# A change to a kernel

A Trainium2 kernel in Tile. Each change is traced through the code before it is run; then its result is given, and at the end why.

## The inputs

From the reference program:

~~~python
kernel_name = 'mk_prb_d2_jaxref_r4_b881b1'
~~~

The reference program's inputs, by name, type and shape:

~~~text
L0_attn_x: float32 [2, 2048, 256]
L0_attn_W_in: float32 [768, 256]
L0_attn_W_out: float32 [256, 256]
L0_attn_W_g1: float32 [128, 256]
L0_attn_W_g2: float32 [256, 128]
L0_attn_ln_w: float32 [256]
L0_ffn_weight: float32 [256, 256]
L0_ffn_bias: float32 [256]
L1_attn_Wq: float32 [256, 256]
L1_attn_bq: float32 [256]
L1_attn_Wk: float32 [256, 256]
L1_attn_bk: float32 [256]
L1_attn_Wv: float32 [256, 256]
L1_attn_bv: float32 [256]
L1_attn_Wf: float32 [256, 256]
L1_attn_bf: float32 [256]
L1_ffn_gate_W: float32 [8, 256]
L1_ffn_W_gate: float32 [8, 1024, 256]
L1_ffn_W_up: float32 [8, 1024, 256]
L1_ffn_W_down: float32 [8, 256, 1024]
~~~

## The kernel

This version passes the check below. Parts that the changes do not touch are left out, as marked.

~~~python
import math
from collections import deque
from contextlib import ExitStack
from functools import partial
from types import SimpleNamespace
import numpy as np
import concourse.bass as bass
import concourse.tile as tile
from concourse import bass_isa, mybir
from concourse._compat import with_exitstack
F32 = mybir.dt.float32
BF16 = mybir.dt.bfloat16
# ... lines 13 to 17 left out
P = 128
B, N, E = 2, 2048, 256
NT = B * N // P
TPB = N // P
ST = 512
NSTRIP = B * N // ST
# ... lines 24 to 26 left out
H1, HD, HR = 16, 16, 32
NG = H1 // 4
CENTER = N // 2
NEG_INF = -1.0e9
NE, FF = 8, 1024
NFC = FF // P
BS = 256
NBLK = (2 * B * N + NE * (BS - 1)) // BS
SPARE = B * N
RW = E + NE + 1
# ... lines 37 to 42 left out
KR = HD + 4
VC = HD + 1
VW = H1 * VC + HR - VC
class LayerNorm:
    def __init__(self, nc, pool, expo, name=""):
        self.nc, self.pool, self.expo, self.name = nc, pool, expo, name
        self.mv = self.tile("mv", [P, 4, 2])
    def tile(self, name, shape):
        name = f"ln_{name}{self.name}"
        return self.pool.tile(shape, F32, tag=name, name=name)
# ... lines 53 to 59 left out
    def apply(self, dst, src, eps=LN_EPS):
# ... lines 61 to 64 left out
        nc.gpsimd.tensor_tensor(rstd, ve, self.expo, ALU.pow)
# ... lines 66 to 70 left out
def layernorm(nc, pool, dst, src, eps, expo):
    norm = LayerNorm(nc, pool, expo)
    norm.see(src, 0)
    norm.apply(dst, src, eps)
def mx_dequantised(nc, pool, src, outs=1):
# ... lines 76 to 84 left out
    scale = pool.tile([P, nb], F32, tag="mx_scale", name="mx_scale")
    nc.vector.tensor_scalar(scale, amax, 1.0 / 7.5, 1e-30, ALU.mult, ALU.max)
    rscale = pool.tile([P, nb], F32, tag="mx_rscale", name="mx_rscale")
    nc.vector.reciprocal(rscale, scale)
    nscale = pool.tile([P, nb], F32, tag="mx_nscale", name="mx_nscale")
    nc.vector.tensor_scalar(nscale, scale, -1.0, None, ALU.mult)
    v = work("v")
    nc.vector.tensor_tensor(
        blocks(v), blocks(x), rscale.unsqueeze(2).to_broadcast([P, nb, 32]), ALU.mult
# ... lines 94 to 107 left out
    nc.gpsimd.tensor_tensor(
        blocks(v), blocks(nr), nscale.unsqueeze(2).to_broadcast([P, nb, 32]), ALU.mult
# ... lines 110 to 112 left out
def two_layers(ctx: ExitStack, tc: tile.TileContext, a: dict, out: bass.AP):
    nc = tc.nc
    const = ctx.enter_context(tc.tile_pool(name="const", bufs=1))
    def load(name, shape, view=None, eng=None, dt=F32):
        t = const.tile(shape, dt, tag=name, name=name)
        (eng or nc.sync).dma_start(out=t, in_=view if view is not None else a[name])
        return t
    c = SimpleNamespace()
    c.ident = load("ident", [P, P])
    c.expo = const.tile([P, 4], F32, tag="expo", name="expo")
    nc.vector.memset(c.expo, -0.5)
    c.ones_row = const.tile([1, P], F32, tag="ones_row", name="ones_row")
# ... lines 125 to 131 stand in the diff
    c.normed = dram.tile([B * N, E], F32, tag="normed", name="normed")
    c.normed_v = c.normed.rearrange("(t p) e -> p t e", p=P)
    c.qk = dram.tile([2, 2, P, B * N], F32, tag="qk", name="qk")
    c.v = dram.tile([B * N, VW], F32, tag="v", name="v")
    c.x_in = a["x"].rearrange("b n e -> (b n) e").rearrange("(t p) e -> p t e", p=P)
    c.out_v = out[0 : B * N, :].rearrange("(t p) e -> p t e", p=P)
    usual_way(tc, a, out, c)
    general = nc.values_load(c.general[0:1, 0:1], min_val=0, max_val=1)
    with tc.If(general > 0):
        general_way(tc, a, out, c)
@with_exitstack
def usual_way(ctx, tc, a, out, c):
    nc = tc.nc
    keep = ctx.enter_context(tc.tile_pool(name="keep", bufs=1))
    acc = keep.tile([P, NT, E], F32, tag="acc", name="acc")
    la = keep.tile([P, NT, NE], F32, tag="la", name="la")
# ... lines 148 to 159 stand in the diff
    layer1_experts(tc, a, out, c, routing)
@with_exitstack
def general_way(ctx, tc, a, out, c):
    nc = tc.nc
    keep = ctx.enter_context(tc.tile_pool(name="gkeep", bufs=1))
    acc = keep.tile([P, NT, E], F32, tag="acc", name="acc")
    xn2T = keep.tile([P, 2, B * N], F32, tag="xn2T", name="xn2T")
# ... lines 167 to 192 stand in the diff
            pool.tile([P, N], F32, tag=f"{name}{g}", name=f"{name}{g}") for name in ("q", "k")
        ]
        for j, name in enumerate(("brows_q", "brows_k")):
            for h in range(4):
                at = h * HR + HD
                self.nc.sync.dma_start(
                    out=self.heads[g][j][at : at + KR - HD, :], in_=self.a[name][g * 4 + h]
                )
    def load(self, b, g):
        tokens = slice(b * N, (b + 1) * N)
        for h in range(4):
            row = (g * 4 + h) * HD
            for j in range(2):
                self.nc.sync.dma_start(
                    out=self.heads[g][j][h * HR : h * HR + HD, :],
                    in_=self.c.qk[j, row // P, row % P : row % P + HD, tokens],
                )
    def load_values(self, b, g, va):
        self.nc.sync.dma_start(
            out=va,
            in_=self.c.v[b * N : (b + 1) * N, g * 4 * VC : g * 4 * VC + 3 * VC + HR].rearrange(
                "(t p) d -> p t d", p=P
# ... lines 215 to 230 stand in the diff
        self.w = [
            load(name, [P, 2, E], a[name].rearrange("(c p) o -> p c o", p=P))
            for name in ("cwq", "cwk")
        ]
        self.wv = load("wvg", [P, 2, E + NE], a["wvg"].rearrange("(c p) o -> p c o", p=P))
        self.bias = [columns("bq"), columns("bk")]
        nc.vector.tensor_scalar(self.bias[0], self.bias[0], HD**-0.5, None, ALU.mult)
# ... lines 238 to 246 stand in the diff
    def queries_keys(self, s, xT, pool, psum, mm):
        nc, c = self.nc, self.c
        tokens = slice(s * ST, (s + 1) * ST)
        squares = []
        for j in range(2):
            for g in range(2):
                ps = psum.tile([P, ST], F32, tag="mm", name="qk_ps")
                for e in range(2):
                    mm(
                        ps, lhsT=self.w[j][:, e, g * P : (g + 1) * P], rhs=xT[:, e, :],
                        start=e == 0, stop=e == 1,
                    )
                qk = pool.tile([P, ST], F32, tag="qk", name="qk")
                nc.scalar.activation(
                    qk, ps, AF.Identity, bias=self.bias[j][:, g : g + 1],
                    scale=1.0 if j else HD**-0.5,
# ... lines 263 to 268 left out
    def greatest(self, s, squares, psum, mm):
# ... lines 270 to 274 left out
        self.nc.vector.tensor_reduce(self.norms[:, 0, s : s + 1], ps, AX.X, ALU.max)
    def values(self, s, xT, psum, mm):
        nc, c = self.nc, self.c
        for n in range(4):
            ps = psum.tile([P, E + NE], F32, tag="mm", name="vg_ps")
            for e in range(2):
                mm(
                    ps, lhsT=xT[:, e, n * P : (n + 1) * P], rhs=self.wv[:, e, :],
                    start=e == 0, stop=e == 1,
                )
            nc.scalar.copy(
                self.by_head[:, n, :, 0:HD], ps[:, 0:E].rearrange("p (h d) -> p h d", d=HD)
            )
            nc.vector.tensor_scalar(
                self.la[:, 4 * s + n, :], ps[:, E : E + NE], -20.0, None, ALU.mult
            )
        nc.sync.dma_start(
# ... lines 292 to 298 stand in the diff
    p1 = ctx.enter_context(tc.tile_pool(name="l0p1", bufs=1))
    p2 = ctx.enter_context(tc.tile_pool(name="l0p2", bufs=2))
    ps_m = ctx.enter_context(tc.tile_pool(name="l0ps_m", bufs=6, space=PSUM))
    ps_s = ctx.enter_context(tc.tile_pool(name="l0ps_s", bufs=2, space=PSUM))
    def mm(*args, **kwargs):
        tc.keep_in_program_order(nc.tensor.matmul(*args, **kwargs))
    def load_x(s):
        ts = slice(4 * s, 4 * s + 4)
        nc.sync.dma_start(out=acc[:, ts, :], in_=c.x_in[:, ts, :])
    def load(name, shape, view, eng):
        t = w.tile(shape, F32, tag=name, name=name)
        eng.dma_start(out=t, in_=view)
# ... lines 311 to 328 stand in the diff
            ps = ps_m.tile([P, 4, P], F32, tag="mm", name="tr")
            for n in range(4):
                tc.keep_in_program_order(
                    nc.tensor.transpose(ps[:, n, :], parts[n][:, e * P : (e + 1) * P], ident)
                )
            flat = ps.rearrange("p c t -> p (c t)")
            if scale is not None:
                nc.scalar.mul(dst[:, e, :], flat, scale[:, e : e + 1])
            else:
                nc.scalar.copy(dst[:, e, :], flat)
    def tiles(t):
# ... lines 340 to 346 left out
    def quantised_weight():
        wd = mx_dequantised(nc, p1, wq_nat, 2)
        for e in range(2):
            ps = ps_m.tile([P, 2, P], F32, tag="mm", name="wtr")
            for o in range(2):
                tc.keep_in_program_order(
                    nc.tensor.transpose(ps[:, o, :], wd[:, o, e * P : (e + 1) * P], ident)
                )
            nc.scalar.copy(wdT[:, e, :], ps.rearrange("p o k -> p (o k)"))
    class Strip:
        def __init__(self, s):
            self.s = s
            self.ts = slice(4 * s, 4 * s + 4)
            self.x = acc[:, self.ts, :]
            self.first = s % (NSTRIP // B) == 0
            self.last = (s + 1) % (NSTRIP // B) == 0
        def norm_x(self):
            self.xn = p2.tile([P, 4, E], F32, tag="xn", name="xn", bufs=1)
            norm = LayerNorm(nc, p2, expo, "x")
            norm.see(self.x, 0)
            norm.apply(self.xn, self.x)
            nc.gpsimd.tensor_tensor(
                self.x, self.x, ffnb.unsqueeze(1).to_broadcast([P, 4, E]), ALU.add
# ... lines 370 to 373 left out
        def values_gates(self):
# ... lines 375 to 377 left out
            for n in range(4):
# ... lines 379 to 386 left out
                if n % 2:
                    part = self.soft[:, n - 1 : n + 1, :]
                    nc.scalar.activation(part, self.logit[:, n - 1 : n + 1, :], AF.Exp, scale=-1.0)
                    nc.scalar.activation(part, part, AF.Ln, bias=1.0)
        def quantise(self):
# ... lines 392 to 394 left out
        def queries(self):
# ... lines 396 to 409 left out
            for h, (ps, ls) in enumerate(found):
                cs = ps_m.tile([P, 4, P], F32, tag="mm", name="c_ps")
                for n in range(4):
                    mm(
                        cs[:, n, :], lhsT=self.soft[:, n, h * P : (h + 1) * P], rhs=sums[:, 0, :],
                        start=True, stop=True,
                    )
                nc.scalar.activation(
                    spans[:, self.s, h, :, :],
# ... lines 419 to 427 left out
        def keys(self):
            self.kt = p2.tile([P, 4, E], F32, tag="kt", name="kt", bufs=1)
            for n2 in range(2):
                ps = ps_m.tile([P, 2, E], F32, tag="mm", name="k_ps")
                for n in range(2):
                    mm(
                        ps[:, n, :], lhsT=sums[:, 1, :], rhs=self.soft[:, 2 * n2 + n, :],
                        start=True, stop=True,
                    )
                part = self.kt[:, 2 * n2 : 2 * n2 + 2, :]
                nc.vector.tensor_tensor(
                    part, ps, self.logit[:, 2 * n2 : 2 * n2 + 2, :], ALU.subtract
                )
                nc.scalar.activation(part, part, AF.Exp)
        def gates(self):
# ... lines 443 to 448 left out
        def gates_end(self):
            self.gate = p2.tile([P, 4, E], F32, tag="gate", name="gate", bufs=1)
            for n2 in range(2):
                ps = ps_m.tile([P, 2, E], F32, tag="mm", name="g_ps")
                for n in range(2):
                    t = slice((2 * n2 + n) * P, (2 * n2 + n + 1) * P)
                    mm(ps[:, n, :], lhsT=self.g1T[:, t], rhs=wg2T, start=True, stop=True)
                part = self.gate[:, 2 * n2 : 2 * n2 + 2, :]
                nc.scalar.activation(part, ps, AF.Exp, scale=-1.0)
                nc.scalar.activation(part, part, AF.Ln, bias=1.0)
                nc.scalar.activation(part, part, AF.Exp, scale=-1.0)
        def quantised_columns(self):
            self.xdT = p2.tile([P, 2, ST], F32, tag="xdT", name="xdT", bufs=1)
            transposed(self.xdT, [self.xd[n // 2][:, n % 2, :] for n in range(4)])
        def key_columns(self):
            self.k = p2.tile([P, HG, ST], F32, tag="k", name="k", bufs=1)
            for h in range(HG):
                ps = ps_m.tile([P, 4, P], F32, tag="mm", name="k_tr")
                for n in range(4):
                    tc.keep_in_program_order(
                        nc.tensor.transpose(ps[:, n, :], self.kt[:, n, h * P : (h + 1) * P], ident)
                    )
                nc.vector.tensor_copy(self.k[:, h, :], ps.rearrange("p n t -> p (n t)"))
        def weights(self):
            k, q = self.k, self.q
            self.attn = attns[self.s % 2]
            for h in range(HG):
                ps = ps_m.tile([P, 4, P], F32, tag="mm", name="a_ps")
                for n in range(4):
                    left, right = (
                        slice(n * P + i * 64, n * P + (i + 1) * 64) for i in range(2)
# ... lines 480 to 488 left out
                for i in range(2):
                    at = slice(i * 64, (i + 1) * 64)
                    nc.vector.tensor_tensor(
                        self.attn[at, 4 * h : 4 * h + 4, i * 64 :], ps[at, :, i * 64 :],
                        upto[at, i * 64 :].unsqueeze(1).to_broadcast([64, 4, P - i * 64]),
# ... lines 494 to 496 left out
            self.norm = LayerNorm(nc, p2, expo, "o")
        def chunk(self, n):
# ... lines 499 to 502 left out
            for h in range(HG):
                hs = slice(h * P, (h + 1) * P)
# ... lines 505 to 513 left out
            if not (self.last and n == 3):
                ds_ps = ps_s.tile([P, HG, P], F32, tag="sm", name="ds_ps")
                for h in range(HG):
                    hs = slice(h * P, (h + 1) * P)
# ... lines 518 to 521 left out
                after = spans[:, s, :, n + 1, 0] if n < 3 else spans[:, s + 1, :, 0, 0]
                to_next = p2.tile([P, HG], F32, tag="to_next", name="to_next")
                nc.vector.tensor_tensor(to_next, spans[:, s, :, n, 1], after, ALU.mult)
# ... lines 525 to 538 left out
        def columns_o(self):
            self.onT = p2.tile([P, 2, ST], F32, tag="onT", name="onT", bufs=1)
            transposed(self.onT, tiles(self.og), lnw)
        def sum_up(self):
            self.norm = LayerNorm(nc, p2, expo, "2")
            for n2 in range(2):
                ps = ps_m.tile([P, 2, E], F32, tag="mm", name="y_ps")
                for n in range(2):
                    t = slice((2 * n2 + n) * P, (2 * n2 + n + 1) * P)
# ... lines 548 to 552 left out
                    for e in range(2):
                        mm(
                            ps[:, n, :], lhsT=self.onT[:, e, t], rhs=woutT[:, e, :],
                            start=False, stop=e == 1,
                        )
                part = self.x[:, 2 * n2 : 2 * n2 + 2, :]
                nc.vector.tensor_tensor(part, part, ps, ALU.add)
                self.norm.see(part, 2 * n2)
        def norm_2(self):
            self.xn2 = p2.tile([P, 4, E], F32, tag="og", name="xn2", bufs=1)
            self.norm.apply(self.xn2, self.x)
            nc.sync.dma_start(out=c.normed_v[:, self.ts, :], in_=self.xn2)
        def columns_2(self):
            self.xT = p2.tile([P, 2, ST], F32, tag="xn2T", name="xn2T", bufs=1)
            transposed(self.xT, tiles(self.xn2))
        def queries_keys(self):
            self.squares = projections.queries_keys(self.s, self.xT, p2, ps_m, mm)
        def values(self):
            projections.values(self.s, self.xT, ps_m, mm)
        def greatest(self):
            projections.greatest(self.s, self.squares, ps_m, mm)
    state = None
    nc.scalar.preload_act_table_set("natural_log_exp_and_others")
    strips = [Strip(s) for s in range(NSTRIP)]
# ... lines 577 to 587 stand in the diff
        after = strips[s + 1] if s + 1 < NSTRIP else None
        later = strips[s + 2] if s + 2 < NSTRIP else None
        before = strips[s - 1] if s else None
        now.weights()
        if after:
            after.values_gates()
            after.quantise()
        now.chunk(0)
        now.chunk(1)
        if after:
            after.queries()
        now.chunk(2)
        now.chunk(3)
# ... lines 601 to 606 stand in the diff
        if after:
            after.keys()
        now.sum_up()
        now.norm_2()
        if before:
            before.values()
        if after:
            after.key_columns()
            after.quantised_columns()
            after.gates()
        if later:
            later.columns_x()
        if after:
            after.gates_end()
# ... lines 621 to 637 stand in the diff
    ps_a = ctx.enter_context(tc.tile_pool(name="l0ps_a", bufs=2, space=PSUM))
    ps_m = ctx.enter_context(tc.tile_pool(name="l0ps_m", bufs=2, space=PSUM))
    ps_s = ctx.enter_context(tc.tile_pool(name="l0ps_s", bufs=2, space=PSUM))
    def load_x(s):
        nc.sync.dma_start(out=acc[:, 4 * s : 4 * s + 4, :], in_=x_in[:, 4 * s : 4 * s + 4, :])
    def load(name, shape, view, eng, dt=F32):
        t = w.tile(shape, dt, tag=name, name=name)
        eng.dma_start(out=t, in_=view)
        return t
    load_x(0)
    winT = load("winT", [P, 2, 3 * E], a["winT"].rearrange("(c p) o -> p c o", p=P), nc.scalar)
    wq_nat = load("ffnw", [P, 2, E], a["ffnw"].rearrange("(c p) k -> p c k", p=P), nc.sync)
    wg1T = load("wg1T", [P, 2, P], a["wg1T"].rearrange("(c p) o -> p c o", p=P), nc.scalar)
    wg2T = load("wg2T", [P, E], a["wg2T"], nc.scalar)
    woutT = load("woutT", [P, 2, E], a["woutT"].rearrange("(c p) o -> p c o", p=P), nc.scalar)
# ... lines 653 to 658 stand in the diff
            for c in range(4):
                nc.tensor.transpose(ps[:, c, :], src[:, c, e * P : (e + 1) * P], ident)
            flat = ps.rearrange("p c t -> p (c t)")
            if scale is not None:
                nc.vector.tensor_scalar(dst[:, e, :], flat, scale[:, e : e + 1], None, ALU.mult)
            else:
                nc.scalar.copy(dst[:, e, :], flat)
    wd = mx_dequantised(nc, p1, wq_nat)
    wdT = w.tile([P, 2, E], F32, tag="wdT", name="wdT")
    for e in range(2):
        ps = ps_m.tile([P, 2, P], F32, tag="mm", name="wtr")
        for o in range(2):
            nc.tensor.transpose(ps[:, o, :], wd[:, o, e * P : (e + 1) * P], ident)
        nc.scalar.copy(wdT[:, e, :], ps.rearrange("p o k -> p (o k)"))
    for s in range(1, NSTRIP):
        load_x(s)
    state = None
    for s in range(NSTRIP):
        x = acc[:, 4 * s : 4 * s + 4, :]
        xn = p2.tile([P, 4, E], F32, tag="xn", name="xn", bufs=1)
        layernorm(nc, p2, xn, x, LN_EPS, expo)
# ... lines 680 to 736 left out
        def products(ql, kl, level):
# ... lines 738 to 744 left out
            nc.vector.copy_predicated(
                attn, lvl[:, level : level + 1, :].to_broadcast([P, HG * 4, P]), ps
            )
        products(q, k, 0)
        for level in range(LEVELS + 1):
# ... lines 750 to 762 left out
            nc.gpsimd.tensor_tensor(
                rb[:, :, 0, :], rb[:, :, 0, :],
                fb[:, :, 1, hb - 1 : hb].to_broadcast([P, nb, hb]), ALU.mult,
            )
            nc.vector.tensor_tensor(
                fb[:, :, 1, :], fb[:, :, 1, :],
                fb[:, :, 0, hb - 1 : hb].to_broadcast([P, nb, hb]), ALU.mult,
            )
        og = p2.tile([P, 4, E], F32, tag="og", name="og", bufs=1)
        for c in range(4):
            cs = slice(c * P, (c + 1) * P)
            if s % (NSTRIP // B) == 0 and c == 0:
# ... lines 775 to 777 left out
            for h in range(HG):
                hs = slice(h * P, (h + 1) * P)
# ... lines 780 to 789 left out
            if c == 3 and (s + 1) % (NSTRIP // B) == 0:
                continue
            kt_ps = ps_s.tile([P, HG, P], F32, tag="sm", name="kt_ps")
            for h in range(HG):
                nc.tensor.transpose(kt_ps[:, h, :], kr[:, h, cs], ident)
# ... lines 795 to 809 left out
        layernorm(nc, p2, og, og, LN_EPS, expo)
        onT = p2.tile([P, 2, ST], F32, tag="onT", name="onT", bufs=1)
        transposed(onT, og, lnw)
        for c2 in range(2):
            ps = ps_m.tile([P, 2, E], F32, tag="mm", name="y_ps")
            for c in range(2):
                ct = c2 * 2 + c
                ts = slice(ct * P, (ct + 1) * P)
                for e in range(2):
                    nc.tensor.matmul(
                        ps[:, c, :], lhsT=onT[:, e, ts], rhs=woutT[:, e, :],
# ... lines 821 to 826 left out
                nc.tensor.matmul(ps[:, c, :], lhsT=ones_row, rhs=ffnb, start=False, stop=True)
            t0 = 4 * s + 2 * c2
            nc.vector.tensor_tensor(
                acc[:, t0 : t0 + 2, :], x[:, 2 * c2 : 2 * c2 + 2, :], ps, ALU.add
            )
        xn2 = p2.tile([P, 4, E], F32, tag="xn2", name="xn2", bufs=1)
        layernorm(nc, p2, xn2, acc[:, 4 * s : 4 * s + 4, :], LN_EPS, expo)
        nc.sync.dma_start(out=normed_v[:, 4 * s : 4 * s + 4, :], in_=xn2)
# ... lines 835 to 837 left out
        for c in range(4):
            for e in range(2):
                nc.tensor.matmul(
                    lg_ps[:, c, :], lhsT=xT[:, e, c * P : (c + 1) * P], rhs=gwT[:, e, :],
                    start=e == 0, stop=e == 1,
                )
        nc.scalar.mul(la[:, 4 * s : 4 * s + 4, :], lg_ps, -20.0)
class Sinkhorn:
    def __init__(self, nc, pool, psum, la, ones_mat):
        self.nc, self.pool, self.psum, self.la, self.ones_mat = nc, pool, psum, la, ones_mat
        self.done = 0
        self.csum = None
    def exp(self):
        ex = self.pool.tile([P, NT, NE], F32, tag="sk_ex", name="sk_ex")
        self.nc.scalar.activation(ex, self.la, AF.Exp)
        return ex
    def take(self, t, axis):
        t = t.unsqueeze(axis).to_broadcast([P, NT, NE])
        self.nc.vector.tensor_tensor(self.la, self.la, t, ALU.subtract)
    def rows(self):
        nc, pool, la, exp, take = self.nc, self.pool, self.la, self.exp, self.take
        if self.done == SINKHORN_ITERS:
            return
        first = self.done == 0
        if first:
            rmax = pool.tile([P, NT], F32, tag="sk_r", name="sk_r")
            nc.vector.tensor_reduce(rmax, la, AX.X, ALU.max)
            take(rmax, 2)
        ex = exp()
        rsum = pool.tile([P, NT], F32, tag="sk_r", name="sk_r")
        nc.vector.tensor_reduce(rsum, ex, AX.X, ALU.add)
        rlog = pool.tile([P, NT], F32, tag="sk_r", name="sk_r")
        nc.scalar.activation(rlog, rsum, AF.Ln)
        take(rlog, 2)
        if first:
            cmax = pool.tile([P, NE], F32, tag="sk_c", name="sk_c")
            nc.vector.tensor_reduce(cmax, la.rearrange("p t e -> p e t"), AX.X, ALU.max)
            gmax = pool.tile([P, NE], F32, tag="sk_c", name="sk_c")
            nc.gpsimd.partition_all_reduce(gmax, cmax, P, bass_isa.ReduceOp.max)
            take(gmax, 1)
        ex = exp()
        self.csum = pool.tile([P, NE], F32, tag="sk_c", name="sk_c")
        nc.vector.tensor_reduce(self.csum, ex.rearrange("p t e -> p e t"), AX.X, ALU.add)
# ... lines 881 to 892 left out
def general_attention(ctx, tc, a, acc, xn2T, la, c, routing):
    nc = tc.nc
    ident, ones_row, ones_mat = c.ident, c.ones_row, c.ones_mat
    w = ctx.enter_context(tc.tile_pool(name="l1w", bufs=1))
    p2 = ctx.enter_context(tc.tile_pool(name="l1p2", bufs=2))
    ps_sc = ctx.enter_context(tc.tile_pool(name="l1ps_sc", bufs=2, space=PSUM))
    ps_o = ctx.enter_context(tc.tile_pool(name="l1ps_o", bufs=2, space=PSUM))
    ps_m = ctx.enter_context(tc.tile_pool(name="l1ps_m", bufs=2, space=PSUM))
    def load(name, shape, view, eng):
        t = w.tile(shape, F32, tag=name, name=name)
        eng.dma_start(out=t, in_=view)
        return t
# ... lines 905 to 912 left out
    bf = load("bf", [1, E], a["bf"].unsqueeze(0), nc.sync)
# ... lines 914 to 918 left out
    nc.vector.tensor_copy(ident_bf, ident)
# ... lines 920 to 924 left out
    router = Sinkhorn(nc, p2, ps_m, la, ones_mat)
    def project(b, g):
        gs = slice(g * P, (g + 1) * P)
        qa = p2.tile([P, N], F32, tag="qa", name="qa")
        ka = p2.tile([P, N], F32, tag="ka", name="ka")
        for n in range(N // ST):
            ns = slice(n * ST, (n + 1) * ST)
            ts = slice(b * N + n * ST, b * N + (n + 1) * ST)
            for dst, wm, rows in ((qa, wq, qrows), (ka, wk, krows)):
# ... lines 934 to 938 left out
                nc.tensor.matmul(ps, lhsT=rows[:, gs], rhs=pos[:, ns], start=False, stop=True)
                if dst is qa:
                    nc.scalar.mul(dst[:, ns], ps, HD**-0.5)
# ... lines 942 to 944 left out
        for k4 in range(TPB // 4):
            ps = ps_m.tile([P, 4, P], F32, tag="mm", name="v_ps")
            for c in range(4):
# ... lines 948 to 953 left out
                nc.tensor.matmul(ps[:, c, :], lhsT=ones_row, rhs=vrow[:, gs], start=False, stop=True)
# ... lines 955 to 957 left out
    def flush():
        while pending:
            qa, q0, nm = pending.pop(0)
            ps = ps_m.tile([P, P], F32, tag="mm", name="nm_ps")
            nc.tensor.transpose(ps, nm.rearrange("p h r -> p (h r)"), ident)
            nc.vector.tensor_tensor(qa[:, q0 : q0 + P], qa[:, q0 : q0 + P], ps, ALU.add)
    def maxima(g, qt, qa, ka):
        forward = g < NG // 2
        for qs in range(4):
# ... lines 967 to 970 left out
            for n, kc in enumerate(chunks):
# ... lines 972 to 974 left out
                for pair in range(2):
                    sc = ps_sc.tile([P, 2, ST], F32, tag="sc", name="sc_max")
                    for j in range(2):
                        hs = slice((pair * 2 + j) * HR, (pair * 2 + j + 1) * HR)
# ... lines 979 to 998 left out
    def attend(g, qt, qa, ka, va):
# ... lines 1000 to 1003 left out
        def weighted_sum(n, kb, c0, c1, pt):
            for h in range(4):
                hs = slice(h * HR, (h + 1) * HR)
# ... lines 1007 to 1010 left out
        for n, kb in enumerate(kbs):
            ks = slice(kb * P, (kb + 1) * P)
# ... lines 1013 to 1017 left out
            for pair in range(2):
                sc = ps_sc.tile([P, 2, ST], F32, tag="sc", name="sc_exp")
                for j in range(2):
                    hs = slice((pair * 2 + j) * HR, (pair * 2 + j + 1) * HR)
# ... lines 1022 to 1047 left out
    def project_out(b, g, qt, o_sb):
        for q2 in range(2):
            ps = ps_m.tile([P, 2, E], F32, tag="mm", name="y_ps")
            for c in range(2):
                cs = slice((q2 * 2 + c) * P, (q2 * 2 + c + 1) * P)
# ... lines 1053 to 1055 left out
                if g == 0:
                    nc.tensor.matmul(ps[:, c, :], lhsT=ones_row, rhs=bf, start=False, stop=True)
            t0 = b * TPB + qt * 4 + q2 * 2
            nc.vector.tensor_tensor(acc[:, t0 : t0 + 2, :], acc[:, t0 : t0 + 2, :], ps, ALU.add)
    steps = [(b, g, qt) for b in range(B) for g in range(NG) for qt in range(N // ST)]
    operands = {}
    def prepare(n):
        b, g, qt = steps[n]
        if qt == 0:
            operands[b, g] = project(b, g)
        maxima(g, qt, *operands[b, g][:2])
# ... lines 1067 to 1069 left out
    for n, (b, g, qt) in enumerate(steps):
# ... lines 1071 to 1075 left out
        router.rows()
        o_sb = attend(g, qt, *operands[b, g])
        router.columns()
        if n + 1 == SINKHORN_ITERS:
            pi = p2.tile([P, NT, NE], F32, tag="sk_ex", name="sk_pi")
            nc.scalar.activation(pi, la, AF.Exp)
            for _ in routing.steps(p2, ps_m, pi):
                pass
            to_send = [partial(routing.send, p2, s) for s in range(NT // 2)]
        elif to_send:
# ... lines 1086 to 1093 left out
class DirectSinkhorn:
    def __init__(self, nc, pool, psum, la, pi, grown, ones_mat):
        self.nc, self.pool, self.psum, self.ones_mat = nc, pool, psum, ones_mat
        self.la, self.pi, self.grown = la, pi, grown
    def scale(self, sums, axis):
        nc = self.nc
        by = self.pool.tile([P, sums.shape[1]], F32, tag=f"sk_by{axis}", name="sk_by")
        nc.vector.reciprocal(by, sums)
        nc.vector.tensor_tensor(
            self.pi, self.pi, by.unsqueeze(axis).to_broadcast([P, NT, NE]), ALU.mult
# ... lines 1104 to 1107 left out
    def steps(self):
        nc, pool, pi = self.nc, self.pool, self.pi
        rmax = pool.tile([P, NT], F32, tag="sk_r", name="sk_r")
        nc.vector.tensor_reduce(rmax, self.la, AX.X, ALU.max)
        nc.vector.tensor_tensor(
            self.la, self.la, rmax.unsqueeze(2).to_broadcast([P, NT, NE]), ALU.subtract
        )
        nc.scalar.activation(pi, self.la, AF.Exp)
# ... lines 1116 to 1130 left out
def _blocks():
    blocks = {}
    for g in range(NG):
# ... lines 1134 to 1139 left out
        for qt in range(N // ST):
# ... lines 1141 to 1148 left out
            for j in away:
                parts = []
                for pair in range(2):
                    width = min(ST, reach[pair] - 1 - P * (j - 1))
                    if width > 0:
                        width = -(-width // 32) * 32
                        parts.append((pair, 0, width) if forward else (pair, ST - width, ST))
                if parts:
                    found.append((qt * 4 - j if forward else qt * 4 + 3 + j, parts, None))
# ... lines 1158 to 1160 left out
def attention(ctx, tc, a, acc, la, norms, spans, c, operands, routing):
    nc = tc.nc
    w = ctx.enter_context(tc.tile_pool(name="aw", bufs=1))
    p2 = ctx.enter_context(tc.tile_pool(name="ap2", bufs=2))
    ps_sc = ctx.enter_context(tc.tile_pool(name="aps_sc", bufs=3, space=PSUM))
    ps_o = ctx.enter_context(tc.tile_pool(name="aps_o", bufs=1, space=PSUM))
    ps_m = ctx.enter_context(tc.tile_pool(name="aps_m", bufs=1, space=PSUM))
    ident = c.ident
    load = operands.load
    values = operands.values
    def load_values(b, g):
        operands.load_values(
# ... lines 1173 to 1183 left out
    nc.sync.dma_start(out=bf, in_=a["bf"].unsqueeze(0).to_broadcast([P, E]))
    for g in range(1, NG):
        operands.make(w, g)
        load(0, g)
    bvb = w.tile([P, 2, P], F32, tag="bvb", name="bvb")
    nc.vector.tensor_copy(bvb, bv.unsqueeze(2).to_broadcast([P, 2, P]))
# ... lines 1190 to 1193 left out
    for s in range(NSTRIP):
        ts = slice(4 * s, 4 * s + 4)
        nc.gpsimd.tensor_tensor(
            acc[:, ts, :], acc[:, ts, :], bf.unsqueeze(1).to_broadcast([P, 4, E]), ALU.add
# ... lines 1198 to 1200 left out
    def router():
        yield from DirectSinkhorn(nc, p2, ps_m, la, pi, grown, c.ones_mat).steps()
# ... lines 1203 to 1209 left out
    def decide():
        high = p2.tile([P, 1], F32, tag="high", name="high")
        nc.vector.tensor_reduce(high, norms[:, 0, :], AX.X, ALU.max)
# ... lines 1213 to 1223 left out
        inside = p2.tile([P, NSTRIP * HG * 8], F32, tag="sk_part", name="inside", bufs=1)
        nc.vector.tensor_scalar(
            inside, spans.rearrange("p s h n j -> p (s h n j)"), math.exp(-SPAN), None, ALU.is_ge
# ... lines 1227 to 1231 left out
        nc.tensor.matmul(ps[:, 0:P], lhsT=high, rhs=ident, start=True, stop=True)
# ... lines 1233 to 1248 left out
    def normalise(b, g, qt, o_sb):
        if (b, qt) not in attended:
            attended[b, qt] = p2.tile([P, 4, E], F32, tag=f"on{qt}", name="on", bufs=1)
        ps = ps_m.tile([P, 4, P], F32, tag="mm", name="o_tr")
        for n in range(4):
            nc.tensor.transpose(ps[:, n, :], o_sb[:, n * P : (n + 1) * P], ident)
        by_head = ps.rearrange("p n (h r) -> p n h r", r=HR)
        inv = p2.tile([P, 4, 4], F32, tag="inv", name="inv")
        nc.vector.reciprocal(inv, by_head[:, :, :, HD])
        nc.vector.tensor_tensor(
            attended[b, qt][:, :, g * 64 : (g + 1) * 64].rearrange("p n (h d) -> p n h d", d=HD),
            by_head[:, :, :, 0:HD], inv.unsqueeze(3).to_broadcast([P, 4, 4, HD]), ALU.mult,
# ... lines 1261 to 1264 left out
        on = attended.pop((b, qt))
        onT = p2.tile([P, 2, ST], F32, tag="onT", name="onT", bufs=1)
        for e in range(2):
            ps = ps_m.tile([P, 4, P], F32, tag="mm", name="on_tr")
            for n in range(4):
                nc.tensor.transpose(ps[:, n, :], on[:, n, e * P : (e + 1) * P], ident)
# ... lines 1271 to 1273 left out
        for n2 in range(2):
            ps = ps_m.tile([P, 2, E], F32, tag="mm", name="f_ps")
            for n in range(2):
                ts = slice((2 * n2 + n) * P, (2 * n2 + n + 1) * P)
# ... lines 1278 to 1282 left out
            ts = slice(t0 + 2 * n2, t0 + 2 * n2 + 2)
            nc.vector.tensor_tensor(acc[:, ts, :], acc[:, ts, :], ps, ALU.add)
            yield
        nc.sync.dma_start(out=c.out_v[:, t0 : t0 + 4, :], in_=acc[:, t0 : t0 + 4, :])
    def scores(step, kb, parts, diag):
        b, g, qt = step
        q, k = operands.heads[g]
        pt = p2.tile([P, 4, ST], F32, tag="pt", name="pt", bufs=4)
        for pair, c0, c1 in parts:
            sc = ps_sc.tile([P, 2, ST], F32, tag="sc", name="sc")
            for j in range(2):
                rows = slice((pair * 2 + j) * HR, (pair * 2 + j) * HR + KR)
                nc.tensor.matmul(
                    sc[:, j, c0:c1], lhsT=k[rows, kb * P : (kb + 1) * P],
                    rhs=q[rows, qt * ST + c0 : qt * ST + c1], start=True, stop=True,
# ... lines 1298 to 1301 left out
        if diag is not None:
            part = pt[:, :, diag : diag + P]
            way = mask[:, 1 if g < NG // 2 else 0, :]
            nc.vector.tensor_tensor(
                part, part, way.unsqueeze(1).to_broadcast([P, 4, P]), ALU.min
            )
        return pt
    def weighted_sums(step, kb, parts, pt, o_ps, first, last):
        va = values[step[:2]]
        for pair, c0, c1 in parts:
# ... lines 1312 to 1318 left out
    for b in range(B):
        for g in range(NG):
            for qt in range(N // ST):
# ... lines 1322 to 1324 left out
                for n, (kb, parts, diag) in enumerate(found):
                    units.append(((b, g, qt), kb, parts, diag, n == 0, [n == m for m in of],
                                  n == len(found) - 1))
    chores, rest, background = deque(), [], router()
    waiting = deque()
    o_ps = None
    def add_up():
        nonlocal o_ps
        step, kb, parts, pt, first, last, done = waiting.popleft()
        if first:
            o_ps = ps_o.tile([P, ST], F32, tag="o", name="o_ps")
        weighted_sums(step, kb, parts, pt, o_ps, first, last)
# ... lines 1337 to 1344 left out
    for n, (step, kb, parts, diag, first, last, done) in enumerate(units):
        if first and step[2] == 0:
            b, g = step[:2]
            after = b * NG + g + 1
            if after < B * NG:
                load_values(*divmod(after, NG))
        pt = scores(step, kb, parts, diag)
        waiting.append((step, kb, parts, pt, first, last, done))
# ... lines 1353 to 1356 left out
        elif chores:
# ... lines 1358 to 1368 left out
class Routing:
    def __init__(self, nc, pool, a, c):
        self.nc, self.a, self.c = nc, a, c
        def load(name, shape):
            t = pool.tile(shape, F32, tag=name, name=name)
            nc.sync.dma_start(out=t, in_=a[name])
            return t
        self.tri = load("tri", [P, P])
        self.pidx = load("pidx", [P, 1])
        self.bidx = load("bidx", [P, NBLK, NE])
        self.eidx = load("eidx", [P, NBLK, NE])
        self.before = load("before", [P, NE * NE])
        self.weights, self.first, self.second = (
            pool.tile([P, NT, NE], F32, tag=name, name=name)
            for name in ("weights", "first", "second")
        )
        self.mine = pool.tile([P, NBLK, NE], F32, tag="mine", name="mine")
        self.wrow = pool.tile([P, NBLK], I32, tag="wrow", name="wrow")
        self.places = [
            pool.tile([P, NT], I32, tag=name, name=name) for name in ("place0", "place1")
        ]
    def steps(self, pool, psum, pi):
# ... lines 1391 to 1395 left out
        mine = pi.unsqueeze(3).to_broadcast(shape)
        other = pi.unsqueeze(2).to_broadcast(shape)
# ... lines 1398 to 1405 left out
        nc.vector.tensor_tensor(
            equal_f, equal_f, self.before.unsqueeze(1).to_broadcast(flat), ALU.mult
# ... lines 1408 to 1414 left out
        part = tile_("sk_part", [P, NT, NE], tag="sk_part")
        for r, mark, to in ((0, first, self.weights), (1, second, part)):
            nc.vector.tensor_scalar(mark, rank, float(r), None, ALU.is_equal)
            nc.vector.tensor_tensor(
                to, mark, pi[:, :, r : r + 1].to_broadcast([P, NT, NE]), ALU.mult
            )
            yield
        nc.vector.tensor_tensor(self.weights, self.weights, part, ALU.add)
# ... lines 1423 to 1448 left out
        nc.vector.tensor_scalar(number, count, float(BS - 1), None, ALU.add)
        nc.vector.tensor_scalar(number, number, BS.bit_length() - 1, None, ALU.logical_shift_right)
# ... lines 1451 to 1462 left out
        nc.vector.tensor_scalar(start, start, float(BS), None, ALU.mult)
        yield
        nc.vector.tensor_tensor(place, place, upto, ALU.add)
        nc.vector.tensor_tensor(
            place, place, start.unsqueeze(1).to_broadcast([P, NT, NE]), ALU.add
        )
        yield
        for to, mark in zip(self.places, (first, second)):
# ... lines 1471 to 1474 left out
            nc.vector.tensor_scalar(to, at, float(NBLK * BS - 1), None, ALU.min)
            yield
        ended = tile_("ended", [P, NBLK, NE], tag="sk_equal")
        nc.vector.tensor_tensor(
            ended, end.unsqueeze(1).to_broadcast([P, NBLK, NE]), self.bidx, ALU.is_le
        )
        expert = tile_("expert", [P, NBLK])
# ... lines 1482 to 1484 left out
        nc.vector.tensor_tensor(
            self.mine, self.eidx, expert.unsqueeze(2).to_broadcast([P, NBLK, NE]), ALU.is_equal
        )
        row = tile_("row", [P, NBLK])
        nc.vector.tensor_scalar(row, expert, float(P), self.pidx, ALU.mult, ALU.add)
        nc.vector.tensor_copy(self.wrow, row)
    def send(self, pool, s):
        nc, a, c = self.nc, self.a, self.c
        ts = slice(2 * s, 2 * s + 2)
        rows = pool.tile([P, 2, RW], F32, tag="rows", name="rows", bufs=3)
        nc.sync.dma_start(out=rows[:, :, 0:E], in_=c.normed_v[:, ts, :])
        nc.gpsimd.tensor_copy(rows[:, :, E : E + NE], self.weights[:, ts, :])
        nc.sync.dma_start(out=rows[:, :, E + NE : E + NE + 1], in_=a["number"][:, ts, :])
        for n in range(2):
            for to in self.places:
                nc.gpsimd.indirect_dma_start(
                    out=c.table, in_=rows[:, n, :], in_offset=None,
# ... lines 1502 to 1506 left out
def layer1_experts(ctx, tc, a, out, c, routing):
    nc = tc.nc
    table, ident, mine, wrow = c.table, c.ident, routing.mine, routing.wrow
    wp = ctx.enter_context(tc.tile_pool(name="moew", bufs=2))
    p2 = ctx.enter_context(tc.tile_pool(name="moe", bufs=2))
    ps_h = ctx.enter_context(tc.tile_pool(name="moeps_h", bufs=4, space=PSUM))
    ps_y = ctx.enter_context(tc.tile_pool(name="moeps_y", bufs=2, space=PSUM))
    ps_t = ctx.enter_context(tc.tile_pool(name="moeps_t", bufs=2, space=PSUM))
    NC = BS // P
# ... lines 1516 to 1522 left out
    def load(b):
        wgu = gather(b, "wgateup", 2).rearrange("p (j c f) -> p j c f", j=2, c=2)
        wd = gather(b, "wdown", 3).rearrange("p (c d) -> p c d", c=NFC)
        xb = p2.tile([P, NC, RW], F32, tag="xb", name="xb", bufs=3)
        nc.sync.dma_start(
            out=xb, in_=table[b * BS : (b + 1) * BS, :].rearrange("(c p) r -> p c r", p=P)
        )
        return wgu, wd, xb
    def open_rows(b, xb):
        ps = ps_t.tile([P, 2, BS], F32, tag="tr", name="tr")
        for e in range(2):
            for c in range(NC):
                nc.tensor.transpose(
                    ps[:, e, c * P : (c + 1) * P], xb[:, c, e * P : (e + 1) * P], ident
# ... lines 1537 to 1539 left out
        by = p2.tile([P, NC, NE], F32, tag="by", name="by", bufs=4)
# ... lines 1541 to 1592 left out
def _constants():
# ... lines 1594 to 1625 left out
    c["before"] = np.tile((np.arange(NE)[None, :] < np.arange(NE)[:, None]).reshape(1, -1), (P, 1)).astype(f32)
# ... lines 1627 to 1639 left out
        for r, part in ((0, high[h % len(high)]), (2, low[h % len(low)])):
# ... lines 1641 to 1652 left out
        for r, part in ((0, high[h % half]), (2, low[h % half])):
# ... lines 1654 to 1725 left out
~~~

## The check

Each version is built for the chip and then run in the instruction-level simulator with its race detector on. The run must end, and the outputs must be finite and agree with the reference within bounds. A version can fail by a data race, a semaphore race, a deadlock, NaN or inf, wrong values, a read of memory that it has not written, or a refusal by the build. The simulator fills memory that was never written with NaN and refuses most reads of bytes that still belong to an earlier tile. Tile gives a tile its slot at its first write; tiles of one tag take their slots in the order in which the code first writes them, while other ready work may be reordered; a deadlock over slots is found when the kernel is built.

## Change 1, to the kernel above

~~~diff
--- before.py
+++ after.py
@@ -125,7 +125,6 @@
     nc.vector.memset(c.ones_row, 1.0)
     c.ones_mat = const.tile([P, P], F32, tag="ones_mat", name="ones_mat")
     nc.vector.memset(c.ones_mat, 1.0)
-    c.gwT = load("gwT", [P, 2, NE], a["gwT"].rearrange("(c p) e -> p c e", p=P), nc.scalar)
     c.general = const.tile([1, 1], I32, tag="general", name="general")
     dram = ctx.enter_context(tc.tile_pool(name="dram", bufs=1, space=bass.MemoryType.DRAM))
     c.table = dram.tile([NBLK * BS, RW], F32, tag="table", name="table")
@@ -148,12 +147,17 @@
     norms = keep.tile([P, 1, NSTRIP], F32, tag="norms", name="norms")
     spans = keep.tile([P, NSTRIP, HG, 4, 2], F32, tag="spans", name="spans")
     operands = Operands(nc, keep, a, c)
+    fill = Fill(nc, keep, a, out, c)
+    def besides(s):
+        if s == 0:
+            fill.begin()
+            operands.make_first()
+        elif s < NSTRIP - 2:
+            fill.rows(s - 1, NSTRIP - 3)
+        elif s == NSTRIP - 2:
+            operands.load_first()
     with tc.tile_pool(name="proj", bufs=1) as pool:
-        projections = Projections(tc, pool, a, c, norms, la)
-        layer0(
-            tc, a, acc, spans, c, projections,
-            {0: partial(fill_spare, nc, keep, a, out, c), NSTRIP - 2: operands.load_first},
-        )
+        layer0(tc, a, acc, spans, c, Projections(tc, pool, a, c, norms, la), besides)
     later = ctx.enter_context(tc.tile_pool(name="later", bufs=1))
     routing = Routing(nc, later, a, c)
     attention(tc, a, acc, la, norms, spans, c, operands, routing)
@@ -167,26 +171,34 @@
     la = keep.tile([P, NT, NE], F32, tag="la", name="la")
     general_layer0(tc, a, acc, xn2T, la, c)
     later = ctx.enter_context(tc.tile_pool(name="glater", bufs=1))
-    fill_spare(nc, later, a, out, c)
+    fill = Fill(nc, later, a, out, c)
+    fill.begin()
+    fill.rows(0, 1)
     routing = Routing(nc, later, a, c)
     general_attention(tc, a, acc, xn2T, la, c, routing)
     for s in range(NSTRIP):
         ts = slice(4 * s, 4 * s + 4)
         nc.sync.dma_start(out=c.out_v[:, ts, :], in_=acc[:, ts, :])
     layer1_experts(tc, a, out, c, routing)
-def fill_spare(nc, pool, a, out, c):
-    spare = pool.tile([P, RW], F32, tag="spare", name="spare")
-    nc.sync.dma_start(out=spare, in_=a["spare"])
-    nc.sync.dma_start(out=out[SPARE:, :], in_=spare[:, 0:E])
-    nc.sync.dma_start(
-        out=c.table.rearrange("(n p) r -> p n r", p=P),
-        in_=spare.unsqueeze(1).to_broadcast([P, NBLK * BS // P, RW]),
-    )
+class Fill:
+    def __init__(self, nc, pool, a, out, c):
+        self.nc, self.a, self.out, self.c = nc, a, out, c
+        self.spare = pool.tile([P, RW], F32, tag="spare", name="spare")
+    def begin(self):
+        self.nc.sync.dma_start(out=self.spare, in_=self.a["spare"])
+        self.nc.sync.dma_start(out=self.out[SPARE:, :], in_=self.spare[:, 0:E])
+    def rows(self, part, parts):
+        n = NBLK * BS // P
+        part = slice(part * n // parts, (part + 1) * n // parts)
+        self.nc.sync.dma_start(
+            out=self.c.table.rearrange("(n p) r -> p n r", p=P)[:, part, :],
+            in_=self.spare.unsqueeze(1).to_broadcast([P, part.stop - part.start, RW]),
+        )
 class Operands:
     def __init__(self, nc, pool, a, c):
         self.nc, self.a, self.c = nc, a, c
         self.heads, self.values = {}, {}
-        self.make(pool, 0)
+        self.pool = pool
         self.first_values = pool.tile([P, TPB, 3 * VC + HR], F32, tag="va0", name="va0")
     def make(self, pool, g):
         self.heads[g] = [
@@ -215,16 +227,23 @@
             ),
         )
         self.values[b, g] = va
+    def make_first(self):
+        self.make(self.pool, 0)
     def load_first(self):
         self.load(0, 0)
         self.load_values(0, 0, self.first_values)
 class Projections:
     def __init__(self, tc, pool, a, c, norms, la):
         self.tc, self.nc, self.c, self.norms, self.la = tc, tc.nc, c, norms, la
-        nc = self.nc
+        self.pool, self.a = pool, a
+        self.rows = pool.tile([P, 4, VW], F32, tag="v17", name="v17")
+        self.nc.gpsimd.memset(self.rows, 0.0)
+        self.nc.gpsimd.memset(self.by_head[:, :, :, HD : HD + 1], 1.0)
+    def load(self):
+        nc, pool, a = self.nc, self.pool, self.a
         def load(name, shape, view):
             t = pool.tile(shape, F32, tag=name, name=name)
-            nc.scalar.dma_start(out=t, in_=view)
+            nc.sync.dma_start(out=t, in_=view)
             return t
         def columns(name):
             return load(name, [P, 2], a[name].rearrange("(g p) -> p g", p=P))
@@ -238,9 +257,6 @@
         own = load("own", [P, HR], a["own"])
         self.own = pool.tile([P, HR], BF16, tag="own_bf", name="own_bf")
         nc.vector.tensor_copy(self.own, own)
-        self.rows = pool.tile([P, 4, VW], F32, tag="v17", name="v17")
-        nc.gpsimd.memset(self.rows, 0.0)
-        nc.gpsimd.memset(self.by_head[:, :, :, HD : HD + 1], 1.0)
     @property
     def by_head(self):
         return self.rows[:, :, 0 : H1 * VC].rearrange("p c (h d) -> p c h d", d=VC)
@@ -292,7 +308,7 @@
             out=c.v.rearrange("(t p) d -> p t d", p=P)[:, 4 * s : 4 * s + 4, :], in_=self.rows
         )
 @with_exitstack
-def layer0(ctx, tc, a, acc, spans, c, projections, also):
+def layer0(ctx, tc, a, acc, spans, c, projections, besides):
     nc = tc.nc
     ident, expo = c.ident, c.expo
     w = ctx.enter_context(tc.tile_pool(name="l0w", bufs=1))
@@ -311,18 +327,24 @@
         return t
     def rows(name):
         return a[name].rearrange("(c p) o -> p c o", p=P)
-    load_x(0)
+    for n in range(2):
+        nc.sync.dma_start(
+            out=acc[:, 2 * n : 2 * n + 2, :], in_=c.x_in[:, 2 * n : 2 * n + 2, :]
+        )
     wvf = load("wvf", [P, 2, 2 * E], rows("wvf"), nc.scalar)
-    wq_nat = load("ffnw", [P, 2, E], rows("ffnw"), nc.sync)
     wqT = load("wqT", [P, 2, E], rows("wqT"), nc.scalar)
+    sums = load("sums", [P, 2, P], a["sums"], nc.scalar)
     wg1T = load("wg1T", [P, 2, P], rows("wg1T"), nc.scalar)
     wg2T = load("wg2T", [P, E], a["wg2T"], nc.scalar)
-    sums = load("sums", [P, 2, P], a["sums"], nc.scalar)
-    woutT = load("woutT", [P, 2, E], rows("woutT"), nc.scalar)
-    lnw = load("lnw", [P, 2], a["lnw"].rearrange("(c p) -> p c", p=P), nc.sync)
+    load_x(1)
     ffnb = load("ffnb", [P, E], a["ffnb"].unsqueeze(0).to_broadcast([P, E]), nc.sync)
     upto = load("upto", [P, P], a["upto"], nc.sync)
-    for s in range(1, NSTRIP):
+    wq_nat = load("ffnw", [P, 2, E], rows("ffnw"), nc.sync)
+    lnw = load("lnw", [P, 2], a["lnw"].rearrange("(c p) -> p c", p=P), nc.sync)
+    woutT = load("woutT", [P, 2, E], rows("woutT"), nc.sync)
+    load_x(2)
+    projections.load()
+    for s in range(3, NSTRIP):
         load_x(s)
     def transposed(dst, parts, scale=None):
         for e in range(2):
@@ -577,11 +599,10 @@
     def begin(strip):
         strip.norm_x()
         strip.columns_x()
-    begin(strips[0])
-    quantised_weight()
     now = strips[0]
-    for piece in (now.values_gates, now.quantise, now.queries, now.keys, now.gates,
-                  now.key_columns, now.quantised_columns, now.gates_end):
+    begin(now)
+    for piece in (now.values_gates, now.queries, now.gates, now.keys, now.gates_end,
+                  now.key_columns, now.quantise):
         piece()
     begin(strips[1])
     for s, now in enumerate(strips):
@@ -601,6 +622,9 @@
         now.norm_o()
         if before:
             before.queries_keys()
+        else:
+            now.quantised_columns()
+            quantised_weight()
         now.columns_o()
         if later:
             later.norm_x()
@@ -621,17 +645,14 @@
         if before:
             before.greatest()
         now.columns_2()
-        if s in also:
-            also[s]()
+        besides(s)
     now.queries_keys()
     now.values()
     now.greatest()
 @with_exitstack
 def general_layer0(ctx, tc, a, acc, xn2T, la, c):
     nc = tc.nc
-    ident, expo, ones_row, gwT, x_in, normed_v = (
-        c.ident, c.expo, c.ones_row, c.gwT, c.x_in, c.normed_v
-    )
+    ident, expo, ones_row, x_in, normed_v = c.ident, c.expo, c.ones_row, c.x_in, c.normed_v
     w = ctx.enter_context(tc.tile_pool(name="l0w", bufs=1))
     p1 = ctx.enter_context(tc.tile_pool(name="l0p1", bufs=1))
     p2 = ctx.enter_context(tc.tile_pool(name="l0p2", bufs=2))
@@ -653,6 +674,7 @@
     lnw = load("lnw", [P, 2], a["lnw"].rearrange("(c p) -> p c", p=P), nc.sync)
     ffnb = load("ffnb", [1, E], a["ffnb"].unsqueeze(0), nc.sync)
     lvl = load("lvl", [P, LEVELS + 1, P], a["lvl"], nc.sync, I32)
+    gwT = load("gwT", [P, 2, NE], a["gwT"].rearrange("(c p) e -> p c e", p=P), nc.scalar)
     def transposed(dst, src, scale=None):
         for e in range(2):
             ps = ps_m.tile([P, 4, P], F32, tag="mm", name="tr")
~~~

### Trace

**1. The diff, hunk by hunk.**
- `two_layers`: the const tile `c.gwT` goes.
- `usual_way`: a `Fill` object on `keep`; a callback `besides(s)` replaces the dictionary `also`.
- `general_way`: `fill.begin()` and `fill.rows(0, 1)`.
- `Fill`: `fill_spare` is split into a load plus slices of `c.table` rows.
- `Operands`: group 0's heads (tags `q0`, `k0`) are made by `make_first`.
- `Projections`: `rows` and its memsets stay in `__init__`; the loads move to `load()`, on `nc.sync`.
- `layer0` loads: reordered over the queues; strip 0's `acc` comes in halves.
- Prologue: `quantised_weight()` and strip 0's `quantised_columns` leave; `gates` and `gates_end` move; `quantise` goes last.
- Loop: at s = 0 `now.quantised_columns()` and `quantised_weight()` run after `norm_o`. Tags touched: the dequantiser's tags, `xdT`, `wdT`, PSUM `mm`.
- Loop end: `besides(s)`.
- `general_layer0`: a local `gwT` in `l0w`.

**2. Removal of `c.gwT`.** The printed reader is `rhs=gwT[:, e, :]` in `general_layer0`. The new `gwT = load("gwT", [P, 2, NE], ..., nc.scalar)` has the signature `load(name, shape, view, eng, dt=F32)` and precedes it. The usual path's gate logits come from `self.wv` with `E + NE` columns, so they do not need it. Closed.

**3. Does `Fill` cover the whole table?** NSTRIP = 4096/512 = 8. NBLK = (8192 + 2040)//256 = 39, so n = 39·256/128 = 78. `besides` calls `fill.rows(s - 1, 5)` for s = 1..5. The slices are 0:15, 15:31, 31:46, 46:62 and 62:78. Together they are all 78, without overlap. The name `part` is rebound only after both bounds are computed. `spare` is written by `begin` at s = 0, before the first slice reads it. In `general_way`, `rows(0, 1)` gives 0:78. The source's zero step is a broadcast read, and the destination names each element once. `routing.send` writes the table afterwards, and Tile tracks these DRAM tiles. Closed.

**4. Who writes the heads before `load_first`?** At s = 0 `make_first` runs `self.make(self.pool, 0)`, creating `self.heads[0]` and loading rows HD to HD+3 of each head. At s = 6 `load(0, 0)` writes rows 0 to 15 from `c.qk`, tokens 0:2048, which are strips 0 to 3. `before.queries_keys()` handled strip 3 at s = 4. The matmul reads KR = 20 rows per head, all written. Allocating from `keep` inside `layer0` also happened with the old `fill_spare`, and the sizes do not change. Closed.

**5. `Projections`.** `by_head` is a property on `self.rows`, which is allocated one line before its use. `load()` fetches `nc, pool, a`; `columns` and the nested `load` see them. `projections.load()` runs before the loop; the first `queries_keys` is at s = 1. The DMAs have neither cast nor transpose, so the sync queue is legal. Closed.

**6. Layer 0 inputs.** Strip 0 is `acc[:, 0:2]` and `acc[:, 2:4]`; strips 1, 2 and 3 to 7 follow. All eight are loaded once. `wvf`, `wqT`, `sums`, `wg1T`, `wg2T`, `woutT`, `lnw`, `ffnb`, `upto` and `wq_nat` are each loaded, before any `Strip` method runs. Closed.

**7. Prologue order.** `queries` and `keys` use `soft` and `logit` from `values_gates`, still first. `gates` precedes `gates_end`; `key_columns` follows `keys`. `weights()` of strip 0 uses `k` and `q`, both made. Strip 0's `xdT` and the weight `wdT` are first needed at `sum_up`, after the new calls. Data order closes, but slots remain.

**8. Dequantiser slots: can strip 1's `quantise` overtake strip 0's `quantised_columns`?** `quantised_columns` reads `self.xd[n // 2][:, n % 2, :]`, so a strip has two dequantised tiles. `quantise` itself is left out, as is the allocation in `mx_dequantised`. What shows is `def mx_dequantised(nc, pool, src, outs=1)` and `wd = mx_dequantised(nc, p1, wq_nat, 2)`. The weight makes just one output but asks for `outs` 2, whereas the general path takes the default of 1. The natural reading is that the output tag has two slots in `p1`, shared with the strips' pairs.

On that reading the first writes of the tag now run:
- strip 0: tiles 1, 2 (prologue `quantise`);
- strip 1: tiles 3, 4 (`after.quantise()` at s = 0, before `chunk(0)`);
- the weight: tile 5 (`quantised_weight()` after `norm_o`).

Tiles 3 and 4 need 1 and 2 released. Their readers are the transposes in `now.quantised_columns()`, later in the code. Does that alone block? The chunks and queries between them do not read strip 1's `xd`, so other ready work may pass, strip 0's transposes run, and the slots come free. That part closes.

**9. Tile 5.** `wd` needs the slot of strip 1's first tile. The readers of that tile are the transposes of `after.quantised_columns()`, placed after `now.sum_up()`, `now.norm_2()` and `after.key_columns()` in the same trip. The transposes of `wd` are wrapped: `tc.keep_in_program_order(nc.tensor.transpose(ps[:, o, :], wd[:, o, ...], ident))`. Those of `transposed` are wrapped the same way. TensorE must therefore take `wd`'s transposes before strip 1's.

The cycle: `wd` waits for tile 3's slot; tile 3 is released after strip 1's transposes; those are kept behind `wd`'s transposes, which wait for `wd`. Reordering other engines does not cut it. Nor can `wd` take its slot ahead of tiles 3 and 4, since one tag's first writes follow the code's order.

**10. The same tag before the change.** The order was weight (1), strip 0 (2, 3), strip 1 (4, 5). The weight's transposes came directly after its computation, and strip 0's `quantised_columns` ran in the prologue before strip 1's `quantise`. At most two tiles were live, exactly the two slots. In later trips `after.quantise()` is likewise followed by its own `quantised_columns` before the next pair. Only s = 0 now asks for a third tile while two are held.

**11. Other slots at s = 0.** `xdT` has one slot: strip 0's is read in `sum_up(0)`, and strip 1's is written later. `xn` of strip 2 is written by `later.norm_x()`, after strip 1's `quantise`. The `mm` tag has six banks and each new transpose group is copied out at once. No further cycle appears here.

**12. Weighing.** The fill, the heads, the projections and `gwT` all close. The slot cycle of step 9 rests on the output tag in `p1` being shared and having two slots; the allocating lines are hidden, but `outs` = 2 for a single weight points there. If strips used another pool, `wd` would have its own slots and step 8's delay would be harmless. The likelier course is a slot deadlock found as the kernel is built, before any value is computed.

Verdict before the run: it deadlocks (chance of passing: 27 in 100).

### Result

The version deadlocked.

~~~text
DeadlockException: Deadlock detected!
Tile mx_v_598 (needed by I-599, InstTensorTensor from kernel.py::92) is waiting for a slot of tag 'mx_v' (without tag= or offset=, a tile's tag is its name) of pool 'l0p1' (bufs=2); all of that tag's slots are held by mx_v_426, mx_v_448.
Tile to_next_963 (needed by I-964, InstTensorTensor from kernel.py::546) is waiting for a slot of tag 'to_next' (without tag= or offset=, a tile's tag is its name) of pool 'l0p2' (bufs=2); all of that tag's slots are held by to_next_890, to_next_909.
Tile xn_1046 (needed by I-1061, InstTensorScalarPtr from kernel.py::67) is waiting for a slot of tag 'xn' (without tag= or offset=, a tile's tag is its name) of pool 'l0p2' (bufs=1); all of that tag's slots are held by xn_633.
Tile ln_mvx_1895 (needed by I-1901, InstBNStatsAggregate from kernel.py::59) is waiting for a slot of tag 'ln_mvx' (without tag= or offset=, a tile's tag is its name) of pool 'l0p2' (bufs=2); all of that tag's slots are held by ln_mvx_1047, ln_mvx_1476.
Tile ln_stx_2750 (needed by I-2751, InstBNStats from kernel.py::57) is waiting for a slot of tag 'ln_stx' (without tag= or offset=, a tile's tag is its name) of pool 'l0p2' (bufs=2); all of that tag's slots are held by ln_stx_1896, ln_stx_2321.
Tile mx_rscale_842 (needed by I-843, InstReciprocal from kernel.py::88) is waiting for a slot of tag 'mx_rscale' (without tag= or offset=, a tile's tag is its name) of pool 'l0p1' (bufs=1); all of that tag's slots are held by mx_rscale_594.
Tile mx_nscale_844 (needed by I-845, InstTensorScalarPtr from kernel.py::90) is waiting for a slot of tag 'mx_nscale' (without tag= or offset=, a tile's tag is its name) of pool 'l0p1' (bufs=1); all of that tag's slots are held by mx_nscale_596.
Tile mx_scale_862 (needed by I-863, InstTensorScalarPtr from kernel.py::86) is waiting for a slot of tag 'mx_scale' (without tag= or offset=, a tile's tag is its name) of pool 'l0p1' (bufs=1); all of that tag's slots are held by mx_scale_840.
[cut]
~~~

## Trying a fix

Step 9 found this cycle. `mx_v_598`, needed at line 92, is likely the weight's tile 5; `mx_v_426` and `mx_v_448`, strip 1's pair, hold both `l0p1` slots. The patch retires strip 0's pair and the weight before strip 1's `quantise`, without a third slot.

~~~diff
--- before.py
+++ after.py
@@ -613,4 +613,7 @@
         if after:
             after.values_gates()
+            if not before:
+                now.quantised_columns()
+                quantised_weight()
             after.quantise()
         now.chunk(0)
@@ -623,7 +626,4 @@
         if before:
             before.queries_keys()
-        else:
-            now.quantised_columns()
-            quantised_weight()
         now.columns_o()
         if later:
~~~

The first writes become strip 0's pair, the weight, strip 1's pair. Each holder's wrapped transposes now precede the next claim that needs its slot, so two slots suffice. `xdT` and `wdT` are still made once, before `sum_up`, and no tile is added. The work stays out of the prologue. The remaining risk is a fault hidden behind this one, in left-out lines or in the new load and fill order; the traced parts closed, so passing is likely. Chance of passing: 86 in 100.

The patched version passed the check.

The run confirms that the patched order builds and passes; it was not run on a chip. The patch cures the cycle, giving up the placement after `norm_o`. "`xdT` and `wdT` are still made once" holds for `wdT`; `xdT` is made once per strip. The weight's identity was read through left-out allocation lines.

## Why change 1 failed

The deciding rule comes from the check's text and the code together: the slots of one tag go out in the code's order, and the transposes wrapped in `tc.keep_in_program_order` may not pass each other on TensorE. The kernel before the change was protected by running the weight's transposes before the strips' tiles.

The build stops while the instructions are being ordered, so no program exists and nothing reaches a chip.

The trace in hindsight. Step 9 decided it, and it holds. So does step 3's recount of the table slices.

Step 8 rested on left-out allocation lines and on reading `outs` 2 as two slots in `p1`; the message confirms the two slots and the pool. It also settles step 8's doubt, since strip 1's tiles did get their slots. Step 7's first need of `wdT` at `sum_up` rests on left-out lines; the patched version makes it earlier still, so the pass does not test that reading. The trace named no second fault, and the pass of the patched version showed none.

To carry over. When a call that takes tiles of a shared tag is moved in software-pipelined code, write the tag's first writes in order and check that no use of the tile whose slot the new one takes comes, in any kept engine order, behind work that waits for the new tile.
